# PSUM bank assignment and semaphores of the table and weight transposes, with the matching issue lag

A Trainium2 kernel in raw Bass, reviewed for correctness before it was run.

## The reference

~~~python
import numpy as np
import jax
import jax.numpy as jnp
def _softmax(x, axis=-1):
    return jax.nn.softmax(x, axis=axis)
def _gelu(x):
    return jax.nn.gelu(x, approximate=True)
def _silu(x):
    return jax.nn.silu(x)
def _sigmoid(x):
    return jax.nn.sigmoid(x)
def _layernorm(x, axis=-1, eps=1e-05):
    m = jnp.mean(x, axis=axis, keepdims=True)
    v = jnp.var(x, axis=axis, keepdims=True)
    return (x - m) / jnp.sqrt(v + eps)
def _scatter_add(tgt, idx, src, axis=0):
    return tgt.at[idx].add(src)
def _segment_sum(src, seg, n):
    return jax.ops.segment_sum(src, seg, n)
kernel_name = 'mk_gnn_preln_d2_gnn_r8_b52c8a'
def setup_inputs(seed: int=0):
    np.random.seed(seed)
    _w = jnp.asarray
    def _rec_inputs():
        import jax
        import jax.numpy as jnp
        _gk = jax.random.key(seed)
        x = -0.0003713 + 1 * jax.random.normal(jax.random.fold_in(_gk, 1), (6250, 128), jnp.float32)
        _s = jax.random.randint(jax.random.fold_in(_gk, 2), (50000,), 0, 6250, jnp.int32)
        _d = jax.random.randint(jax.random.fold_in(_gk, 3), (50000,), 0, 6250, jnp.int32)
        _loop = jnp.arange(6250, dtype=jnp.int32)
        src = jnp.concatenate([_s, _d, _loop])
        dst = jnp.concatenate([_d, _s, _loop])
        _o = jnp.argsort(dst, stable=True)
        src = src[_o]
        dst = dst[_o]
        edge_attr_128 = -4.0964e-05 + 1.00013 * jax.random.normal(jax.random.fold_in(_gk, 11), (106250, 128), jnp.float32)
        edge_weight = jax.random.uniform(jax.random.fold_in(_gk, 13), (106250,), jnp.float32, 0.0, 0.999999)
        return (x, src, dst, edge_attr_128, edge_weight)
    x, src, dst, edge_attr_128, edge_weight = _rec_inputs()
    def _L0_gnn_setup():
        import jax, jax.numpy as jnp
        import numpy as np
        N, E = (12500, 80000)
        D_IN, D_EDGE, D_OUT = (128, 128, 128)
        key = jax.random.key(seed)
        ks = jax.random.split(key, 7)
        x = jax.random.normal(ks[0], (N, D_IN), jnp.float32)
        src = jax.random.randint(ks[1], (E,), 0, N, dtype=jnp.int32)
        dst = jax.random.randint(ks[2], (E,), 0, N, dtype=jnp.int32)
        edge_index = jnp.stack([src, dst], axis=0)
        edge_weight = jax.random.uniform(ks[3], (E,), jnp.float32)
        edge_attr = jax.random.normal(ks[4], (E, D_EDGE), jnp.float32)
        W_msg = jax.random.normal(ks[5], (2 * D_IN + D_EDGE, D_OUT), jnp.float32) / jnp.sqrt(2.0 * D_IN + D_EDGE)
        W_self = jax.random.normal(ks[6], (D_IN, D_OUT), jnp.float32) / jnp.sqrt(float(D_IN))
        return {'x': x, 'edge_index': edge_index, 'edge_weight': edge_weight, 'edge_attr': edge_attr, 'W_msg': W_msg, 'W_self': W_self}
    _L0_gnn_all = _L0_gnn_setup()
    _L0_gnn_in = {k: v for k, v in _L0_gnn_all.items() if k in ('W_msg', 'W_self')}
    del _L0_gnn_all
    def _L1_gnn_setup():
        import jax, jax.numpy as jnp
        import numpy as np
        N = 6250
        E = 200000
        D_IN = 128
        D_HID = 128
        def _sage_conv(x, src, dst, W_l, b_l, W_r, num_nodes):
            msgs = x[src]
            agg = jax.ops.segment_sum(msgs, dst, num_segments=num_nodes)
            cnt = jax.ops.segment_sum(jnp.ones((src.shape[0],), x.dtype), dst, num_segments=num_nodes)
            mean = agg / jnp.maximum(cnt, 1.0)[:, None]
            return mean @ W_l.T + b_l + x @ W_r.T
        key = jax.random.key(seed)
        k_x, k_e, k1, k2, k3, k4 = jax.random.split(key, 6)
        x = jax.random.normal(k_x, (N, D_IN), dtype=jnp.float32)
        edge_index = jax.random.randint(k_e, (2, E), 0, N, dtype=jnp.int32)
        s1 = 1.0 / np.sqrt(D_IN)
        s2 = 1.0 / np.sqrt(D_HID)
        W1_l = jax.random.uniform(k1, (D_HID, D_IN), jnp.float32, -s1, s1)
        b1_l = jnp.zeros((D_HID,), jnp.float32)
        W1_r = jax.random.uniform(k2, (D_HID, D_IN), jnp.float32, -s1, s1)
        W2_l = jax.random.uniform(k3, (D_HID, D_HID), jnp.float32, -s2, s2)
        b2_l = jnp.zeros((D_HID,), jnp.float32)
        W2_r = jax.random.uniform(k4, (D_HID, D_HID), jnp.float32, -s2, s2)
        return {'x': x, 'edge_index': edge_index, 'W1_l': W1_l, 'b1_l': b1_l, 'W1_r': W1_r, 'W2_l': W2_l, 'b2_l': b2_l, 'W2_r': W2_r}
    _L1_gnn_all = _L1_gnn_setup()
    _L1_gnn_in = {k: v for k, v in _L1_gnn_all.items() if k in ('W1_l', 'b1_l', 'W1_r', 'W2_l', 'b2_l', 'W2_r')}
    del _L1_gnn_all
    return {'x': x, 'src': src, 'dst': dst, 'edge_attr_128': edge_attr_128, 'edge_weight': edge_weight, 'L0_gnn_W_msg': _L0_gnn_in['W_msg'], 'L0_gnn_W_self': _L0_gnn_in['W_self'], 'L1_gnn_W1_l': _L1_gnn_in['W1_l'], 'L1_gnn_b1_l': _L1_gnn_in['b1_l'], 'L1_gnn_W1_r': _L1_gnn_in['W1_r'], 'L1_gnn_W2_l': _L1_gnn_in['W2_l'], 'L1_gnn_b2_l': _L1_gnn_in['b2_l'], 'L1_gnn_W2_r': _L1_gnn_in['W2_r']}
def reference(x, src, dst, edge_attr_128, edge_weight, L0_gnn_W_msg, L0_gnn_W_self, L1_gnn_W1_l, L1_gnn_b1_l, L1_gnn_W1_r, L1_gnn_W2_l, L1_gnn_b2_l, L1_gnn_W2_r):
    import jax
    import jax.numpy as jnp
    def _L0_gnn_ref(x, edge_index, edge_weight, edge_attr, W_msg, W_self):
        import jax, jax.numpy as jnp
        import numpy as np
        N, E = (12500, 80000)
        D_IN, D_EDGE, D_OUT = (128, 128, 128)
        src, dst = (edge_index[0], edge_index[1])
        d = x.shape[1]
        W_i, W_j, W_e = (W_msg[:d], W_msg[d:2 * d], W_msg[2 * d:])
        h_i = x @ W_i
        h_j = x @ W_j
        msg = h_i[dst] + h_j[src] + edge_attr @ W_e
        msg = edge_weight[:, None] * msg
        agg = jax.ops.segment_sum(msg, dst, num_segments=x.shape[0])
        return agg + x @ W_self
    def _L1_gnn_ref(x, edge_index, W1_l, b1_l, W1_r, W2_l, b2_l, W2_r):
        import jax, jax.numpy as jnp
        import numpy as np
        N = 6250
        E = 200000
        D_IN = 128
        D_HID = 128
        def _sage_conv(x, src, dst, W_l, b_l, W_r, num_nodes):
            msgs = x[src]
            agg = jax.ops.segment_sum(msgs, dst, num_segments=num_nodes)
            cnt = jax.ops.segment_sum(jnp.ones((src.shape[0],), x.dtype), dst, num_segments=num_nodes)
            mean = agg / jnp.maximum(cnt, 1.0)[:, None]
            return mean @ W_l.T + b_l + x @ W_r.T
        src, dst = (edge_index[0], edge_index[1])
        num_nodes = x.shape[0]
        h = _sage_conv(x, src, dst, W1_l, b1_l, W1_r, num_nodes)
        h = jax.nn.relu(h)
        h = _sage_conv(h, src, dst, W2_l, b2_l, W2_r, num_nodes)
        return jax.nn.log_softmax(h, axis=-1)
    edge_index = jnp.stack([src, dst])
    h = jnp.maximum(_layernorm(x, axis=-1), 0.0)
    x = x + _L0_gnn_ref(h, edge_index, edge_weight, edge_attr_128, L0_gnn_W_msg, L0_gnn_W_self)
    h = jnp.maximum(_layernorm(x, axis=-1), 0.0)
    x = x + _L1_gnn_ref(h, edge_index, L1_gnn_W1_l, L1_gnn_b1_l, L1_gnn_W1_r, L1_gnn_W2_l, L1_gnn_b2_l, L1_gnn_W2_r)
    return x
_drawn_inputs = setup_inputs
def setup_inputs(seed=0):
    import zlib
    import numpy as np
    out = dict(_drawn_inputs(seed))
    spreads = {'L1_gnn_b1_l': (0.0, 0.8), 'L1_gnn_b2_l': (0.0, 0.613)}
    factors = {'L1_gnn_W1_l': 2.858, 'L1_gnn_W2_l': 2.669}
    for name, (base, spread) in spreads.items():
        noise = np.random.default_rng([zlib.crc32(name.encode()), seed]).standard_normal(out[name].shape)
        drawn = base * np.exp(spread * noise) if base else spread * noise
        out[name] = jnp.asarray(drawn.astype(out[name].dtype))
    for name, factor in factors.items():
        out[name] = (out[name] * factor).astype(out[name].dtype)
    return out
~~~

## The kernel before

This version passed the check below.

Parts that the change does not touch are left out, as marked.

~~~python
from contextlib import ExitStack
import numpy as np
import concourse.bass as bass
from concourse import mybir
from concourse.alu_op_type import AluOpType as ALU
F32 = mybir.dt.float32
I32 = mybir.dt.int32
F32R = mybir.dt.float32r
BF16 = mybir.dt.bfloat16
U8 = mybir.dt.uint8
ACT = mybir.ActivationFunctionType
AX = mybir.AxisListType
N = 6250
E = 106250
D = 128
NB = 49
NP = NB * 128
NT = 831
EP = NT * 128
NV = 277
PADN = 6252
LEADW = 64
FAR = 30000
NWC = 13
NCAND = 18
NG = 70
EPS = 1e-5
ND = 3
NPR = 7
NCOV = 6
NU = 3
NK = 4
NDG = 2
NVS = 2
VB = 8
BG = 38
BM = 34
NPQ = 6
KW = BM // 4
NKW = 13 - KW
PARTS = ((0, 7), (7, NWC))
NMW = 32 * (NB - BM)
START0 = 0
G0 = 1
GE = 6
SUB = 8
LEAD = 1
GAPS = (5, 5, 6, 4, 4, 6)
EVERY = 3
SPACE = 3
WM = 2.2
MEND = 30
UC = 0.37
UF = 0.3
PACE = 12
NX = (5, 4)
AHEAD = 3
NDEN = 27
KPAD = 83424
START1 = 4
LAG = {
    "block_sum.dve": -6, "hot.dve": -2, "block_norm.dve": -3, "count.act": 1,
    "give.act": -1, "block_mix.act": 3, "load_q.dve": 3, "block_mix.dve": 1,
    "count.pe": 1, "load_group.sp": 5, "load_group.dve": 1, "flip_weights.dve": 1, "node_counts.dve": 1,
    "node_counts.sp": 5,
}
LAG2 = {
    "gather_sum.dve": -8, "split.dve": 2, "gather_sum.pe": 1, "give.act": -1,
    "gather1.act": -2, "gather.dve": 1, "give_r.dve": -2, "gather_sum.act": -1, "gather1.pe": -1,
    "give.pe": 1,
}
QG = 7
NJ = 4
NR = 3
def spread(n):
    f = min(max(n / N, 0.0), 1.0)
    return 6.0 * (2 * 50000 * f * (1 - f)) ** 0.5 + 60
def node_span(e0, e1):
    lo = 0
    while lo < N and 17 * (lo + 1) + spread(lo + 1) <= e0:
        lo += 1
    hi = lo
    while hi < NP and 17 * hi - spread(hi) <= e1:
        hi += 1
    return lo, hi
def cover_blocks():
    out = []
    for g in range(NG):
        lo, hi = node_span(1536 * g, min(1536 * g + 1535, EP - 1))
        hi = min(hi, PADN + 4)
        out.append((lo // 128, min((hi + 127) // 128, NB)))
    out[-1] = (out[-1][0], NB)
    return out
def cand_start(w):
    return int(min(max((68 * w - 996) // 128, 0), NT - NCAND))
CI, CIO, CI32, CP, CP32, CDUM, CTHR, CN0, CT0, CLB, CUB, CC1, CC2 = np.cumsum(
    [0, 128, 128, 32, 1, 1, 1, NWC, 2 * NWC, NWC, 1, 1, NWC]).tolist()
NCON = CC2 + NWC
KA, KB, KF, KL, KG, KH, KC = np.cumsum([0, 832, 831, 3, 3, 1, 1]).tolist()
NIDX = 2 * NT + NV + NG
NCHK = KC + NWC * NCAND
def constants():
    p = np.arange(128)
    c = np.zeros((128, NCON), np.float32)
    c[:, CI:CI + 128] = np.eye(128)
    c[:, CIO:CIO + 128] = np.arange(128)
    c[:, CI32:CI32 + 32] = np.arange(32)
    c[:, CP] = p
    c[:, CP32] = p % 32
# ... lines 110 to 125 left out
    return c
def layout(x, src, dst, ea, ew, wm, ws, w1l, b1, w1r, w2l, b2, w2r):
    pad = EP - E
    srcp = np.concatenate([src, np.zeros(pad, np.int32)])
    dstp = np.concatenate([dst, np.full(pad // 2, PADN, np.int32), np.full(pad - pad // 2, PADN + 2, np.int32)])
    ewp = np.concatenate([ew, np.zeros(pad, np.float32)])
# ... lines 132 to 157 left out
    return {
# ... lines 159 to 168 left out
        "wts": np.concatenate([ws, wm[0:D], wm[D:2 * D], wm[2 * D:], w1l.T, w1r.T, w2l.T, w2r.T], 1),
        "bia": np.ascontiguousarray(np.broadcast_to(np.concatenate([b1, b2])[None], (128, 2 * D))),
    }
def build(nc, A, out):
    ctx = ExitStack()
    def sb(name, shape, dt, where=ctx):
        return where.enter_context(nc.sbuf_tensor(name, shape, dt))
    def sem(name):
        return ctx.enter_context(nc.semaphore(name))
    def dram(name, shape, dt):
        return nc.dram_tensor(name, shape, dt, kind="Internal").ap()
# ... lines 180 to 190 left out
    with ctx:
        ps = [ctx.enter_context(nc.psum_tensor(f"ps{i}", [128, 512], F32)) for i in range(4)]
        pc = ctx.enter_context(nc.psum_tensor("pc", [128, 4, 512], F32))
# ... lines 194 to 196 left out
        W = sb("W", [128, 8, D], F32)
# ... lines 198 to 207 left out
        tm = sb("tm", [128, 2, 7], F32)
        ident = con[:, CI:CI + 128]
        iota = con[:, CIO:CIO + 128]
        ip = ps[3][:, :].bitcast(BF16)[:, 0:128]
# ... lines 212 to 220 left out
        OH = sb("OH", [128, 2, NCOV, 128], F32)
# ... lines 222 to 229 left out
        H = sb("H", [128, NB, D], F32)
# ... lines 231 to 237 left out
        JW = sb("JW", [128, 2, 2, 8, 98], BF16)
# ... lines 239 to 271 left out
        AB = sb("AB", [128, 2, 257], F32)
# ... lines 273 to 331 left out
        def common_dve(e):
# ... lines 333 to 337 left out
            cand = chk[:, KC:KC + NWC * NCAND].rearrange("p (k c) -> p k c", c=NCAND)
            link(e, e.tensor_tensor(cnd[:, :, :], cand, thr.unsqueeze(2).broadcast_to([128, NWC, NCAND]), ALU.is_lt))
            link(e, e.tensor_reduce(cnt[:, :], cnd[:, :, :], AX.X, ALU.add))
            link(e, e.scalar_tensor_tensor(c1f[:, :], cnt[:, :], -1.0, con[:, CT0:CT0 + NWC], ALU.add, ALU.add))
# ... lines 342 to 379 left out
            def positions(part):
                k0, k1 = PARTS[part]
                n = k1 - k0
                e.wait_ge(s_rf[part], 16 * n)
                link(e, e.tensor_tensor(rcm[:, k0:k1, :], rows[:, k0:k1, :],
                                        thr[:, k0:k1].unsqueeze(2).broadcast_to([128, n, 128]), ALU.is_lt))
                link(e, e.tensor_reduce(cnt[:, k0:k1], rcm[:, k0:k1, :], AX.X, ALU.add))
                link(e, e.scalar_tensor_tensor(c1f[:, k0:k1], c1f[:, k0:k1], 128.0, cnt[:, k0:k1], ALU.mult, ALU.add))
                if part == 0:
                    e.tensor_scalar(pos[:, k0:k1], c1f[:, k0:k1], 2.0, None, ALU.mult).then_inc(s_pos, 1)
                else:
                    e.tensor_scalar(pos[:, k0:KW], c1f[:, k0:KW], 2.0, None, ALU.mult)
                    e.tensor_scalar(pos[:, KW:NWC], c1f[:, KW:NWC], 3.0, None, ALU.mult).then_inc(s_pos, 1)
            stats(0)
# ... lines 394 to 420 left out
        def common_pool(e):
            e.wait_ge(s_c1, 1)
            for part, (k0, k1) in enumerate(PARTS):
                for k in range(k0, k1):
                    e.indirect_dma_start(rows[:, k, :], None, A["dsr"], bass.IndirectOffsetOnAxis(c1i[:, k:k + 1], 0))\
                        .then_inc(s_rf[part], 16)
# ... lines 427 to 443 left out
        def turns():
# ... lines 445 to 450 left out
            def edge_steps(table, acc, width, first):
# ... lines 452 to 467 left out
                steps += [
                    ("dve", lambda e, t: e.tensor_copy(sdf[:, :], sdt[:, 1:2])),
                    ("dve", lambda e, t: e.tensor_scalar(sdg[:, :], ident, sdf[:, 0:1], None, ALU.mult)),
                    ("pe", lambda e, t: e.matmul(ps[0][:, 0:128], ones[:, :], sdg[:, :], start=True, stop=True)),
                    ("dve", lambda e, t: e.tensor_scalar(sel[:, :], ps[0][:, 0:128], sdf[:, 0:1], None, ALU.is_equal)),
# ... lines 473 to 485 left out
            def flip(o, t):
                return ("pe", lambda e, b: e.transpose(ps[2][:, 128 * o:128 * o + 128], t, ident))
            def mm(o, n, lhs, rhs, start, stop):
                return ("pe", lambda e, b: e.matmul(ps[3][:, o:o + n], lhs, rhs, start=start, stop=stop,
# ... lines 490 to 554 left out
        def general(me):
            def run(e):
# ... lines 557 to 567 left out
                def body(g, n, steps, i):
                    for s, (who, f) in enumerate(steps):
                        if who == me:
# ... lines 571 to 574 left out
                            if who == "pool":
# ... lines 576 to 578 left out
                                e.wait_ge(s_pd[g], i * (16 * own) + 16 * nth)
                                e.sem_inc(s_go[steps[(s + 1) % len(steps)][0]], 16)
                            elif s + 1 < len(steps):
                                ins.then_inc(s_go[steps[s + 1][0]], 16)
                            elif n == 1:
                                ins.then_inc(s_go[groups[g + 1][1][0][0] if g + 1 < len(groups) else "sp"], 16)
                            else:
                                ins.then_inc(s_go[steps[0][0]], 16)
                for g, (n, steps) in enumerate(groups):
                    if any(who == me for who, _ in steps):
                        if n == 1:
                            body(g, n, steps, 0)
                        else:
                            with e.Fori(0, n) as i:
                                body(g, n, steps, i)
                    if n > 1 and steps[0][0] == me and groups[g + 1][1][0][0] != me:
                        e.wait_ge(s_go[me], 16)
                        e.sem_clear(s_go[me])
                        e.sem_inc(s_go[groups[g + 1][1][0][0]], 16)
                if me == "sp":
                    e.wait_ge(s_go[me], 16)
            return run
        tasks = []
        nt = [0]
        def task(name, **parts):
            for who, part in parts.items():
                for i, f in enumerate(part if isinstance(part, list) else [part]):
                    tasks.append((nt[0] + lag.get(name + "." + who, 0) + i * lag.get(name, 0), who, f))
        def tick():
            nt[0] += 1
        lag = dict(LAG)
        cover = cover_blocks()
        first = [min(g for g in range(NG) if cover[g][0] <= b < cover[g][1]) for b in range(NB)]
        final = [max(g for g in range(NG) if cover[g][0] <= b < cover[g][1]) for b in range(NB)]
        assert max(final[b] - first[b] + 1 for b in range(NB)) <= NCOV
        NGP = final[BM - 1] + 1
        GQ0 = first[BM]
        NGQ = NG - GQ0
        thr = con[:, CTHR:CTHR + NWC]
        s_ga = [sem(f"s_ga{i}") for i in range(ND)]
        s_ea = [sem(f"s_ea{i}") for i in range(ND)]
        s_eq = [sem(f"s_eq{i}") for i in range(2)]
        s_xt = [sem(f"s_xt{i}") for i in range(3)]
        s_xs = [sem(f"s_xs{i}") for i in range(3)]
        s_cs = [sem(f"s_cs{i}") for i in range(2)]
        s_gs = [sem(f"s_gs{i}") for i in range(3)]
        s_rr = [sem(f"s_rr{i}") for i in range(2)]
        s_one, s_sw, s_p1, s_pe, s_oh, s_p2, s_ab, s_tr, s_tb, s_li0, s_rd, s_x1, s_q2, s_r2 = [
            sem(n) for n in ("s_one", "s_sw", "s_p1", "s_pe", "s_oh", "s_p2", "s_ab", "s_tr", "s_tb", "s_li0", "s_rd",
                             "s_x1", "s_q2", "s_r2")]
        s_iv, s_tab, s_tt, s_te, s_cn, s_cr, s_jr, s_cm, s_ce, s_sq1, s_q1, s_qe, s_mm = [
            sem(n) for n in ("s_iv", "s_tab", "s_tt", "s_te", "s_cn", "s_cr", "s_jr", "s_cm", "s_ce", "s_sq1", "s_q1",
                             "s_qe", "s_mm")]
        s_t1, s_t2, s_t4, s_t5, s_t6, s_t7 = [sem(f"s_t{i}") for i in (1, 2, 4, 5, 6, 7)]
        s_h, s_pt, s_pv, s_pr, s_pq = [sem(n) for n in ("s_h", "s_pt", "s_pv", "s_pr", "s_pq")]
        reader = {}
        def hand(bank, reads, value):
            before = reader.get(bank)
            reader[bank] = (reads, value)
            def wait(e):
                if before:
                    e.wait_ge(*before)
            return wait
        def group_tiles(g):
            return min(12, NT - 12 * g)
        def stored(e, ring, turns_):
            n = len(ring)
            for k in range(n):
                mine = [m for m in turns_ if m % n == k]
                if mine:
                    e.wait_ge(ring[k], 16 * (max(mine) // n + 1))
        def slots(e):
            e.wait_ge(s_li, 48)
            base = dix[:, NT:NT + NV]
            e.tensor_tensor(drel[:, :].rearrange("p (v j) -> p v j", j=3),
                            dix[:, 0:NT].rearrange("p (v j) -> p v j", j=3),
                            base.unsqueeze(2).broadcast_to([128, NV, 3]), ALU.subtract)
            e.tensor_scalar(rowid[:, :], dix[:, NT + NV:NT + NV + NG], con[:, CP32:CP32 + 1], None, ALU.add)
            link(e, e.tensor_copy(i128[:, :], iota))
            e.tensor_copy(ps[3][:, 0:64], i128[:, :].bitcast(F32))
            e.memset(Dq[:, :, :, 128:129], 1.0)
            link(e, e.memset(Dt[:, :, :, 256:257], 1.0))
            e.sem_inc(s_one, 1)
        def windows(e):
            e.wait_ge(s_wf, 16 * NWC)
            def field(c, out, f):
                f(out[:, 0:KW, :], winr[:, :, :, c], 0)
                link(e, f(out[:, KW:NWC, :], wewr[:, :, :, c], KW))
            def halves(t):
                return t.rearrange("p k (h s) -> p k h s", h=2)
            node0 = con[:, CN0:CN0 + 2 * NWC].rearrange("p (k h) -> p k h", h=2)
            field(1, wdl, lambda o, t, k: e.tensor_tensor(
                halves(o), halves(t),
                node0[:, k:k + o.shape[1], :].unsqueeze(3).broadcast_to([128, o.shape[1], 2, 64]), ALU.subtract))
            field(0, rows, lambda o, t, k: e.tensor_scalar(o, t, 7, None, ALU.arith_shift_right))
            link(e, e.scalar_tensor_tensor(wky[:, :, :], wdl[:, :, :], -1.0, wdl[:, :, :], ALU.add, ALU.mult))
            link(e, e.scalar_tensor_tensor(rcm[:, :, :], wky[:, :, :], 512.0, rows[:, :, :], ALU.mult, ALU.add))
            link(e, e.scalar_tensor_tensor(rcm[:, :, :], wdl[:, :, :], float(NB), rcm[:, :, :], ALU.mult, ALU.add))
            field(0, rows, lambda o, t, k: e.tensor_scalar(o, t, 127, None, ALU.bitwise_and))
            link(e, e.tensor_copy(wky[:, :, :], rows[:, :, :]))
            e.sem_inc(s_tab, 1)
        def node_counts(e):
            here = rows[:, :, 0:64].bitcast(F32)
            for j in range(4):
                h = 64 * (j // 2)
                link(e, e.tensor_scalar(here, wdl[:, :, h:h + 64], float(j % 2), None, ALU.is_equal))
                link(e, e.tensor_reduce(cnq[:, :, j], here, AX.X, ALU.add))
            e.sem_inc(s_cn, 1)
        def cnt_out(e):
            e.wait_ge(s_cn, 1)
            e.dma_start(cnt_d.rearrange("(k p j) o -> p k (j o)", p=128, j=4), cnq).then_inc(s_cr, 16)
            e.wait_ge(s_cr, 16)
            e.dma_start(cn49, cnt_d[0:NP, :].rearrange("(b p) o -> b (p o)", p=128)).then_inc(s_cr, 16)
        def flip_tables(i):
            src, dst = ((rcm, keyT), (wky, remT))[i % 2]
            k0 = 4 * (i // 2)
            n = min(4, NWC - k0)
            bank = hand(2, s_te, i + 1)
            def pe(e):
                if i == 0:
                    e.wait_ge(s_tab, 1)
                bank(e)
                for k in range(n):
                    last = e.transpose(ps[2][:, 128 * k:128 * k + 128], src[:, k0 + k, :], ident)
                last.then_inc(s_tt, 1)
            def act(e):
                e.wait_ge(s_tt, i + 1)
                c = min(128 * n, 32 * NB - 128 * k0)
                e.activation(dst[:, 128 * k0:128 * k0 + c, :],
                             ps[2][:, 0:c].unsqueeze(2).broadcast_to([128, c, 2]), ACT.Copy).then_inc(s_te, 1)
            task("flip_tables", pe=pe, act=act)
        def flip_weights():
            bank = hand(2, s_te, 9)
            def pe(e):
                bank(e)
                for k in range(NKW):
                    a, z = max(32 * BM - 128 * (KW + k), 0), min(32 * NB - 128 * (KW + k), 128)
                    o = 128 * (KW + k) + a - 32 * BM
                    last = e.transpose(ps[2][:, o:o + z - a], wewr[a:z, k, :, 2].bitcast(F32), ident[a:z, a:z])
                last.then_inc(s_tt, 1)
            def dve(e):
                T = [128, NMW, 2]
                e.wait_ge(s_tt, 9)
                link(e, e.tensor_copy(wp[:, 0, :, :], ps[2][:, 0:NMW].unsqueeze(2).broadcast_to(T)))
                link(e, e.tensor_tensor(wre[:, :], ps[2][:, 0:NMW], wp[:, 0, :, 0], ALU.subtract))
                e.sem_inc(s_te, 1)
                link(e, e.tensor_copy(wp[:, 1, :, :], wre[:, :].unsqueeze(2).broadcast_to(T)))
                link(e, e.tensor_tensor(wre[:, :], wre[:, :], wp[:, 1, :, 0], ALU.subtract))
                link(e, e.tensor_copy(wp[:, 2, :, :], wre[:, :].unsqueeze(2).broadcast_to(T)))
            task("flip_weights", pe=pe, dve=dve)
        def flip_counts():
            bank = hand(2, s_iv, 1)
            def pe(e):
                e.wait_ge(s_cr, 32)
                bank(e)
                e.transpose(ps[2][:, 0:NB], cn49, ident[0:NB, 0:NB]).then_inc(s_tt, 1)
            def dve(e):
                e.wait_ge(s_tt, 10)
                link(e, e.tensor_scalar(invc[:, :], ps[2][:, 0:NB], 1.0, None, ALU.max))
                e.sem_inc(s_iv, 1)
                link(e, e.reciprocal(invc[:, :], invc[:, :]))
            task("flip_counts", pe=pe, dve=dve)
        def edge_rows(e, dst, s, g, sems):
            for v in range(group_tiles(g) // 3):
                e0 = 1536 * g + 384 * v
                e.dma_start(dst[:, s, 3 * v:3 * v + 3, :],
                            A["ea"][e0:e0 + 384, :].rearrange("(p j) f -> p j f", j=3)).then_inc(sems[s], 16)
        def slot_weights(e, S, s, g):
            n = group_tiles(g)
            T = [128, n, 32]
            link(e, e.tensor_tensor(S[:, s, 0:n, :], con[:, CI32:CI32 + 32].unsqueeze(1).broadcast_to(T),
                                    drel[:, 12 * g:12 * g + n].unsqueeze(2).broadcast_to(T), ALU.is_equal))
            return e.tensor_tensor(S[:, s, 0:n, :], S[:, s, 0:n, :],
                                   ew[:, 12 * g:12 * g + n].unsqueeze(2).broadcast_to(T), ALU.mult)
        def load_group(g):
            s = g % ND
            def sp(e):
                if g >= ND:
                    e.wait_ge(s_p1, g - ND + 1)
                edge_rows(e, Dt[:, :, :, 128:256], s, g, s_ea)
            def pool(e):
                if g == 0:
                    e.wait_ge(s_hst, 16 * 7)
                    e.wait_ge(s_li, 48)
                if g >= ND:
                    e.wait_ge(s_p1, g - ND + 1)
                for t in range(group_tiles(g)):
                    c = 12 * g + t
                    e.indirect_dma_start(Dt[:, s, t, 0:128], None, h_d, bass.IndirectOffsetOnAxis(idx[:, c:c + 1], 0))\
                        .then_inc(s_ga[s], 16)
            def dve(e):
                if g >= ND:
                    e.wait_ge(s_p1, g - ND + 1)
                slot_weights(e, Sw, s, g).then_inc(s_sw, 1)
            task("load_group", sp=sp, pool=pool, dve=dve)
        def level1(g):
            s = g % ND
            nw = group_tiles(g) // 3
            bank = hand(0, s_pe, g + 1)
            def pe(e):
                if g == 0:
# ... lines 780 to 782 left out
                e.wait_ge(s_sw, g + 1)
                bank(e)
                for j in range(3):
                    for i in range(nw):
# ... lines 787 to 790 left out
            def act(e):
                e.wait_ge(s_p1, g + 1)
                gone = [b for b in range(BM) if first[b] <= g - NPR]
                if gone:
                    assert all(final[b] < g for b in gone)
                    e.wait_ge(s_p2, seq[gone[-1]] + 1)
                e.activation(Pt[0:32 * nw, g % NPR, :], ps[0][0:32 * nw, 0:257], ACT.Copy).then_inc(s_pe, 1)
            task("level1", pe=pe, act=act)
        def load_q(x):
            s = x % 2
            def sp(e):
                if x >= 2:
                    e.wait_ge(s_q1, x - 1)
                edge_rows(e, Dq[:, :, :, 0:128], s, GQ0 + x, s_eq)
            def dve(e):
                if x >= 2:
                    e.wait_ge(s_q1, x - 1)
                slot_weights(e, Sq, s, GQ0 + x).then_inc(s_sq1, 1)
            task("load_q", sp=sp, dve=dve)
        def level1_q(x):
            s = x % 2
            g = GQ0 + x
            nw = group_tiles(g) // 3
            bank = hand(0, s_qe, x + 1)
            def pe(e):
                e.wait_ge(s_eq[s], 64 * (x // 2) + 16 * nw)
                e.wait_ge(s_sq1, x + 1)
                bank(e)
                for j in range(3):
                    for i in range(nw):
                        t = 3 * i + j
                        last = e.matmul(ps[0][32 * i:32 * i + 32, 0:129], Sq[:, s, t, :], Dq[:, s, t, :],
                                        start=(j == 0), stop=(j == 2), skip_group_check=True)
                last.then_inc(s_q1, 1)
            def act(e):
                e.wait_ge(s_q1, x + 1)
                gone = [b for b in range(BM, NB) if first[b] <= g - NPQ]
                if gone:
                    assert all(final[b] < g for b in gone)
                    e.wait_ge(s_p2, seq[gone[-1]] + 1)
                e.activation(Pq[0:32 * nw, x % NPQ, :], ps[0][0:32 * nw, 0:129], ACT.Copy).then_inc(s_qe, 1)
            task("level1_q", pe=pe, act=act)
        seq = {}
        def block_sum(b):
            n = len(seq)
            seq[b] = n
            gs = range(first[b], final[b] + 1)
            bank = hand(1, s_ab, n + 1)
            width, off = (257, 0) if b < BM else (129, 128)
            def rows_in(g):
# ... lines 841 to 849 left out
            def pe(e):
# ... lines 851 to 853 left out
                else:
                    e.wait_ge(s_qe, final[b] - GQ0 + 1)
                bank(e)
                for i, g in enumerate(gs):
                    r = rows_in(g)
# ... lines 859 to 862 left out
            def act(e):
                e.wait_ge(s_p2, n + 1)
                if n >= 2:
                    e.wait_ge(s_tr, n - 1)
                    e.wait_ge(s_rd, n - 1)
                e.activation(AB[:, n % 2, off:257], ps[1][:, 0:width], ACT.Copy).then_inc(s_ab, 1)
            def sp(e):
                if n >= 3:
# ... lines 871 to 874 left out
        def block_flip(b):
            flipped.add(b)
            n = seq[b]
            bank = hand(1, s_tb, n + 1)
            if b >= BM:
                hand(2, s_tb, n + 1)
            def pe(e):
                if n == 0:
                    e.wait_ge(s_ln, 7)
                e.wait_ge(s_ab, n + 1)
                bank(e)
                for o, t in enumerate((AB[:, n % 2, 0:128], AB[:, n % 2, 128:256], H[:, b, :])):
                    if o or b < BM:
                        last = e.transpose(ps[1][:, 128 * o:128 * o + 128], t, ident)
                last.then_inc(s_tr, 1)
            def act(e):
                if n >= 2:
                    e.wait_ge(s_li0, n - 1)
                if b >= BM:
                    e.wait_ge(s_mm, 7 * (b - BM + 1))
                    e.activation(Tb[:, n % 2, 0:128].rearrange("p (w h d) -> p w h d", h=2, d=2), in_order(ps[2][:, 0:128]),
                                 ACT.Copy)
                    e.wait_ge(s_tr, n + 1)
                    e.activation(Tb[:, n % 2, 128:384], ps[1][:, 128:384], ACT.Copy).then_inc(s_tb, 1)
                else:
                    e.wait_ge(s_tr, n + 1)
                    e.activation(Tb[:, n % 2, :], ps[1][:, 0:384], ACT.Copy).then_inc(s_tb, 1)
            task("block_flip", pe=pe, act=act)
        def block_mix(b):
            n = seq[b]
            i = n % 2
            bank = hand(0, s_rd, n + 1)
            def pe(e):
                if n == 0:
                    e.wait_ge(s_lw, 32)
                e.wait_ge(s_tb, n + 1)
                bank(e)
                T = Tb[:, i, :]
                e.matmul(ps[0][:, 0:256], T[:, 256:384], W[:, 0:2, :].rearrange("p k f -> p (k f)"), start=True,
# ... lines 914 to 982 left out
        def give(L, b):
            m = len(turn_of)
            turn_of[L, b] = m
            bank = hand(1, s_pv, m + 1)
            def pe(e):
                e.wait_ge(s_h, m + 1)
                bank(e)
                e.transpose(ps[1][:, 384:512], ht[:, m % 3, :], ident).then_inc(s_pt, 1)
            def act(e):
                e.wait_ge(s_h, m + 1)
                e.dma_start((g1_d, g2_d)[L][128 * b:128 * b + 128, :], ht[:, m % 3, :]).then_inc(s_gs[m % 3], 16)
                e.wait_ge(s_pt, m + 1)
                if m >= 2:
                    e.wait_ge(s_pr, m - 1)
                e.activation(hT[:, m % 2, :], ps[1][:, 384:512], ACT.Copy).then_inc(s_pv, 1)
            task("give", pe=pe, act=act)
        def give_r(L, b):
            m = turn_of[L, b]
            o = (0, 2)[L]
            bank = hand(o, s_pq, m + 1)
            def pe(e):
                e.wait_ge(s_pv, m + 1)
                bank(e)
                e.matmul(ps[o][:, 256:384], hT[:, m % 2, :], W[:, 5 + 2 * L, :], start=True, stop=True)\
                    .then_inc(s_pr, 1)
# ... lines 1008 to 1027 left out
        def every(t, n):
            t = t.rearrange("p (c two) -> p c two", two=2)
            return t.unsqueeze(1).broadcast_to([128, n, t.shape[1], 2])
        def each(t, n):
            return t.unsqueeze(2).broadcast_to([128, t.shape[1], n, 2])
        def hot(i):
            k, mine = octs[i]
            def dve(e):
                if i == 0:
                    e.wait_ge(s_te, 8)
                R = Rt[:, i // 2 % NR, :, :]
                if i % 2 == 0:
                    if i >= 2 * NR:
                        e.wait_ge(s_cm, 2 * (i - 2 * NR + 2))
                    link(e, e.tensor_tensor(pairs(R), every(ip[:, 0:128], 16), each(remT[:, 8 * k:8 * k + 16, :], 64),
                                            ALU.is_equal))
                if i >= NJ:
                    e.wait_ge(s_cm, 2 * (i - NJ + 1))
                J = Jt[:, i % NJ, :, :]
                found = e.tensor_tensor(pairs(J), every(ip[:, 0:98], 8), each(keyT[:, 8 * k:8 * k + 8, :], 49),
                                        ALU.is_equal)
                if mine:
                    m = k - 4 * BM
                    link(e, found)
                    if m >= 2:
                        e.wait_ge(s_cm, 2 * (octs.index((k - 2, True)) + 1))
                    if m % 4 == 0:
                        pair = wp[:, :, 8 * m:8 * m + 32, :].rearrange("p a w two -> p a (w two)").bitcast(F32)
                        link(e, e.tensor_copy(ps[3][:, 256:352].rearrange("p (a w) -> p a w", w=32), pair))
                    for part, to in ((1, JW[:, m % 2, 0, :, :]), (2, JW[:, m % 2, 1, :, :]), (0, J)):
                        found = e.tensor_tensor(pairs(to), pairs(J), each(wpp[:, part, 8 * (m % 4):8 * (m % 4) + 8, :], 49),
                                                ALU.mult)
                found.then_inc(s_jr, 1)
            task("hot", dve=dve)
        def count(t):
            i, v = parts[t]
            k, mine = octs[i]
# ... lines 1065 to 1067 left out
            def pe(e):
                e.wait_ge(s_jr, i + 1)
                if t >= 2:
                    e.wait_ge(s_ce, t - 1)
                for j in range(4):
                    w = 4 * v + j
# ... lines 1074 to 1076 left out
                    for a, J in enumerate(products):
                        for h in range(2):
                            slot = slice(64 * h, 64 * h + 64)
                            to = pc[:, 2 * (t % 2) + h, 128 * j:128 * j + 128].rearrange("p (d q) -> p d q", d=2)
                            last = e.matmul(to[:, :, 0:NB], Rt[slot, i // 2 % NR, w + 8 * (i % 2), :],
                                            J[slot, :].rearrange("p (d q) -> p d q", d=2),
                                            start=(a == 0), stop=(a == len(products) - 1))
                last.then_inc(s_cm, 1)
            def act(e):
                if i % 4 == 0 and not mine and n >= 2:
                    e.wait_ge(s_cs[n % 2], 16 * (n // 2))
                e.wait_ge(s_cm, t + 1)
                if mine and b > BM:
                    e.wait_ge(s_mm, 7 * (b - BM))
                o = 16 * (k % 4) + 8 * v
                dst = (Mt if mine else Cb[:, n % 2, :, :]).rearrange("p q (h c) -> p h q c", h=2)[:, :, :, o:o + 8]
                src = pc[:, 2 * (t % 2):2 * (t % 2) + 2, :].rearrange("p h (c q) -> p h q c", c=8)[:, :, 0:NB, :]
                e.activation(dst, src, ACT.Copy).then_inc(s_ce, 1)
            def sp(e):
                e.wait_ge(s_ce, t + 1)
                e.dma_start(c_d[b], Cb[:, n % 2, :, :]).then_inc(s_cs[n % 2], 16)
            if i % 4 == 3 and v == 1 and not mine:
                task("count", pe=pe, act=act, sp=sp)
            else:
                task("count", pe=pe, act=act)
        def all_counts(e):
            for k in range(2):
                e.wait_ge(s_cs[k], 16 * len(range(k, BG, 2)))
        def weigh(b, j):
            bank = hand(2, s_iv, 1) if j == 0 else None
            def pe(e):
                if j == 0:
                    bank(e)
                    e.wait_ge(s_ce, 2 * (octs.index((4 * b + 3, True)) + 1))
                    if b == BM:
                        e.wait_ge(s_ln, 7)
                for q in range(7 * j, 7 * j + 7):
                    last = e.matmul(ps[2][:, 0:128], H[:, q, :], Mt[:, q, :], start=(q == 0), stop=(q == NB - 1))
                last.then_inc(s_mm, 1)
            task("weigh", pe=pe)
        def in_order(t):
# ... lines 1118 to 1130 left out
        NQG = NB // QG
        late_q = list(range((BM - 6) // 7, (BM - 1) // 7 + 1))
        QO = [[q for q in range(NQG) if q not in late_q] + late_q]
# ... lines 1134 to 1139 left out
        NCK = len(chunks)
        NI = NQG * NCK
# ... lines 1142 to 1147 left out
        HALF = ((0, 4), (4, 7))
        groups = list(range(first[BG], NG)) if BG < NB else []
        NGG = len(groups)
# ... lines 1151 to 1155 left out
        unit_by = [("act", "dve")[t % 2] for t in range(4 * NI)]
        unit_nth = [unit_by[:t + 1].count(unit_by[t]) for t in range(4 * NI)]
        def unit_done(e, t):
            e.wait_ge(s_kv if unit_by[t] == "dve" else s_ka, unit_nth[t])
# ... lines 1160 to 1172 left out
        def cast(t):
# ... lines 1174 to 1176 left out
            def go(e):
                if t < NK:
                    e.wait_ge(s_mm, 7 * (NB - BM))
                    e.wait_ge(s_q1, NGQ)
                    e.wait_ge(s_p2, max(seq[b] for b in range(BM, NB)) + 1)
                e.wait_ge(s_u[i % NU], 16 * (i // NU + 1))
# ... lines 1183 to 1186 left out
                if unit_by[t] == "dve":
                    e.tensor_copy(dst, src).then_inc(s_kv, 1)
                else:
                    e.activation(dst, src, ACT.Copy).then_inc(s_ka, 1)
            task("cast", **{unit_by[t]: go})
        def split_load(L, x):
            n = 7 * L + x
            j = QO[L][x]
            def sp(e):
                if n == 0:
                    all_counts(e)
                    e.wait_ge(s_q1, NGQ)
                stored(e, s_gs, [turn_of[L, b] for b in range(7 * j, 7 * j + 7)])
                if n >= 2:
# ... lines 1201 to 1204 left out
        def split(L, x):
# ... lines 1206 to 1208 left out
            def free(e):
                e.wait_ge(s_s7[n % 2], 16 * (n // 2 + 1))
                if L == 0:
                    e.wait_ge(s_tr, max(seq[b] for b in range(7 * j, 7 * j + 7)) + 1)
                    e.wait_ge(s_mm, 7 * (NB - BM))
                else:
                    e.wait_ge(s_dm, 2 * (unit_at[NCK - 1, QO[0].index(j)] + 1))
            def act(e):
                free(e)
                e.activation(hi[:, sl, :], sp7[:, n % 2, :, :], ACT.Copy).then_inc(s_hl, 1)
            def dve(e):
                free(e)
# ... lines 1221 to 1224 left out
        def dense(t):
# ... lines 1226 to 1231 left out
            def pe(e):
# ... lines 1233 to 1235 left out
                if x == 0 and t % 2 == 0:
                    if k == 0:
                        e.wait_ge(s_ce, len(parts))
                    if k >= AHEAD:
                        e.wait_ge(s_ge, k - AHEAD + 1)
# ... lines 1241 to 1260 left out
        def gather(L, x):
# ... lines 1262 to 1265 left out
            T = [128, n, 32]
# ... lines 1267 to 1294 left out
        def gather1(L, x):
# ... lines 1296 to 1309 left out
            def act(e):
# ... lines 1311 to 1316 left out
                elif L == 1:
                    e.wait_ge(s_g2, NB - BG)
                e.activation(Pg[0:32 * nw, x % NPR, :], ps[0][0:32 * nw, 0:D], ACT.Copy).then_inc(s_ge1, 1)
            task("gather1", pe=pe, act=act)
        gll = {}
        def gather_sum(L, b):
# ... lines 1323 to 1346 left out
            def act(e):
                e.wait_ge(s_g2, y + 1)
                if y >= 2:
                    e.wait_ge(s_ll, gll[y - 2])
                e.activation(gT[:, y % 2, :], ps[1][:, 0:D], ACT.Copy).then_inc(s_gv, 1)
            task("gather_sum", dve=dve, pe=pe, act=act)
        terms = {}
# ... lines 1354 to 1356 left out
        def load_terms(L, bs, kind):
# ... lines 1358 to 1364 left out
            def sp(e):
# ... lines 1366 to 1368 left out
                if n < 2 and L == 0:
                    e.wait_ge(s_p2, NB)
                    e.wait_ge(s_mm, 7 * (NB - BM))
                b0, b1 = 128 * bs[0], 128 * bs[-1] + 128
                e.dma_start(rl[:, slot, 0:len(bs), :], blocks((r1_d, r2_d)[L][b0:b1, :])).then_inc(s_rl[slot], 16)
# ... lines 1374 to 1378 left out
        def apply_w(L, b):
# ... lines 1380 to 1396 left out
            def pe(e):
# ... lines 1398 to 1401 left out
                if m == 0:
                    e.wait_ge(s_ce, len(parts))
                if m >= 2:
                    e.wait_ge(s_y, m - 1)
# ... lines 1406 to 1728 left out
NAMES = ["x", "src", "dst", "edge_attr_128", "edge_weight", "L0_gnn_W_msg", "L0_gnn_W_self", "L1_gnn_W1_l",
         "L1_gnn_b1_l", "L1_gnn_W1_r", "L1_gnn_W2_l", "L1_gnn_b2_l", "L1_gnn_W2_r"]
def kernel(**inputs):
# ... lines 1732 to 1735 left out
    A = {k[3:]: nc.dram_tensor(k, v.shape, mybir.dt.from_np(v.dtype), kind="ExternalInput").ap()
         for k, v in arrays.items()}
    out = nc.dram_tensor("out", (N, D), F32, kind="ExternalOutput").ap()
# ... lines 1739 to 1742 left out
~~~

## The change

The eight table transposes used to share PSUM bank `ps[2]`, so each had to wait for the ScalarE copy of the one before it. They now alternate between `ps[2]` and `ps[0]`, letting TensorE fill one bank while ScalarE empties the other. The weight flip reports its PSUM reads on its own semaphore `s_tw`, because it no longer has to follow the eighth table copy. Its VectorE part is issued one tick later to suit the new timing.

~~~diff
--- before.py
+++ after.py
@@ -60,9 +60,9 @@
 START1 = 4
 LAG = {
     "block_sum.dve": -6, "hot.dve": -2, "block_norm.dve": -3, "count.act": 1,
     "give.act": -1, "block_mix.act": 3, "load_q.dve": 3, "block_mix.dve": 1,
-    "count.pe": 1, "load_group.sp": 5, "load_group.dve": 1, "flip_weights.dve": 1, "node_counts.dve": 1,
+    "count.pe": 1, "load_group.sp": 5, "load_group.dve": 1, "flip_weights.dve": 2, "node_counts.dve": 1,
     "node_counts.sp": 5,
 }
 LAG2 = {
     "gather_sum.dve": -8, "split.dve": 2, "gather_sum.pe": 1, "give.act": -1,
@@ -625,10 +625,10 @@
         s_rr = [sem(f"s_rr{i}") for i in range(2)]
         s_one, s_sw, s_p1, s_pe, s_oh, s_p2, s_ab, s_tr, s_tb, s_li0, s_rd, s_x1, s_q2, s_r2 = [
             sem(n) for n in ("s_one", "s_sw", "s_p1", "s_pe", "s_oh", "s_p2", "s_ab", "s_tr", "s_tb", "s_li0", "s_rd",
                              "s_x1", "s_q2", "s_r2")]
-        s_iv, s_tab, s_tt, s_te, s_cn, s_cr, s_jr, s_cm, s_ce, s_sq1, s_q1, s_qe, s_mm = [
-            sem(n) for n in ("s_iv", "s_tab", "s_tt", "s_te", "s_cn", "s_cr", "s_jr", "s_cm", "s_ce", "s_sq1", "s_q1",
+        s_iv, s_tab, s_tt, s_te, s_tw, s_cn, s_cr, s_jr, s_cm, s_ce, s_sq1, s_q1, s_qe, s_mm = [
+            sem(n) for n in ("s_iv", "s_tab", "s_tt", "s_te", "s_tw", "s_cn", "s_cr", "s_jr", "s_cm", "s_ce", "s_sq1", "s_q1",
                              "s_qe", "s_mm")]
         s_t1, s_t2, s_t4, s_t5, s_t6, s_t7 = [sem(f"s_t{i}") for i in (1, 2, 4, 5, 6, 7)]
         s_h, s_pt, s_pv, s_pr, s_pq = [sem(n) for n in ("s_h", "s_pt", "s_pv", "s_pr", "s_pq")]
         reader = {}
@@ -692,24 +692,25 @@
         def flip_tables(i):
             src, dst = ((rcm, keyT), (wky, remT))[i % 2]
             k0 = 4 * (i // 2)
             n = min(4, NWC - k0)
-            bank = hand(2, s_te, i + 1)
+            o = (2, 0)[i % 2]
+            bank = hand(o, s_te, i + 1)
             def pe(e):
                 if i == 0:
                     e.wait_ge(s_tab, 1)
                 bank(e)
                 for k in range(n):
-                    last = e.transpose(ps[2][:, 128 * k:128 * k + 128], src[:, k0 + k, :], ident)
+                    last = e.transpose(ps[o][:, 128 * k:128 * k + 128], src[:, k0 + k, :], ident)
                 last.then_inc(s_tt, 1)
             def act(e):
                 e.wait_ge(s_tt, i + 1)
                 c = min(128 * n, 32 * NB - 128 * k0)
                 e.activation(dst[:, 128 * k0:128 * k0 + c, :],
-                             ps[2][:, 0:c].unsqueeze(2).broadcast_to([128, c, 2]), ACT.Copy).then_inc(s_te, 1)
+                             ps[o][:, 0:c].unsqueeze(2).broadcast_to([128, c, 2]), ACT.Copy).then_inc(s_te, 1)
             task("flip_tables", pe=pe, act=act)
         def flip_weights():
-            bank = hand(2, s_te, 9)
+            bank = hand(2, s_tw, 1)
             def pe(e):
                 bank(e)
                 for k in range(NKW):
                     a, z = max(32 * BM - 128 * (KW + k), 0), min(32 * NB - 128 * (KW + k), 128)
@@ -720,9 +721,9 @@
                 T = [128, NMW, 2]
                 e.wait_ge(s_tt, 9)
                 link(e, e.tensor_copy(wp[:, 0, :, :], ps[2][:, 0:NMW].unsqueeze(2).broadcast_to(T)))
                 link(e, e.tensor_tensor(wre[:, :], ps[2][:, 0:NMW], wp[:, 0, :, 0], ALU.subtract))
-                e.sem_inc(s_te, 1)
+                e.sem_inc(s_tw, 1)
                 link(e, e.tensor_copy(wp[:, 1, :, :], wre[:, :].unsqueeze(2).broadcast_to(T)))
                 link(e, e.tensor_tensor(wre[:, :], wre[:, :], wp[:, 1, :, 0], ALU.subtract))
                 link(e, e.tensor_copy(wp[:, 2, :, :], wre[:, :].unsqueeze(2).broadcast_to(T)))
             task("flip_weights", pe=pe, dve=dve)
~~~

## The check

The check is the build for the chip, then a run in the instruction-level simulator with its race detector on. The run must end, and the outputs must be finite and agree with the reference within bounds. The ways it can end:

A. it passes
B. a data race: two accesses to the same memory (SBUF, PSUM or DRAM) that nothing orders, a PSUM bank conflict among them
C. a semaphore race: a wait that different increments can meet, or an increment or clear that is not ordered with a wait and can change what the wait sees
D. deadlock or hang: instructions wait on each other for ever, whether the build finds the cycle, the simulator stops, or the run times out
E. NaN or inf turns up in an output or on the way
F. wrong values: finite, but they differ from the reference by more than the check allows
G. a read of memory that was never written or still holds another tile's data, or an access out of bounds
H. the build refuses the kernel: no space, an operand or instruction that the hardware rules do not allow, or a check of the builder such as low-precision accumulation
I. the chip stops the program with an error

## The review, before the run

**Bank 2 (`ps[2]`).** Tables i = 0, 2, 4, 6 register `hand(2, s_te, i + 1)`, which leaves values 1, 3, 5, 7.
- Table 2 waits for `s_te` ≥ 1, table 4 for 3 and table 6 for 5.
- `flip_weights` then waits for `s_te` ≥ 7. ScalarE raises `s_te` in table order, so 7 means table 6, the last bank-2 user, has been copied out.
- Table 7 may still be draining, but it sits in `ps[0]`, a different bank. ScalarE and VectorE reading at once therefore do not collide.
- `flip_counts` inherits `(s_tw, 1)`. `e.sem_inc(s_tw, 1)` follows two linked VectorE instructions that hold every read of `ps[2][:, 0:NMW]`; later splits use only `wre` and `wp`. Safe.

**Bank 0 (`ps[0]`).** This is new sharing with `level1`, `level1_q`, `block_mix`, `give_r` and `gather1`, all of which go through `hand(0, ...)`.
- Odd tables leave `s_te` values 2, 4, 6, 8. The next bank-0 user waits on the last such value, and an odd table waits on whoever read the bank before it.
- This holds only if trace order equals TensorE program order. In `LAG` the sole `.pe` entry is `count.pe`, and `count` writes `pc`. Bank-0 tasks traced under `LAG` therefore keep trace order, provided ticks only grow.
- A use of `ps[0]` in the common phase by VectorE would be covered by `e.wait_ge(s_tab, 1)` in table 0.

**Semaphore counts.**
- `s_te` now has one producer, ScalarE, with eight increments. The visible waits are at most 8, including `e.wait_ge(s_te, 8)` in `hot`.
- Keeping the old ninth increment on VectorE would have been unsafe, since `flip_weights` can now finish before table 7's copy. The separate `s_tw` removes that.
- `s_tt` still comes only from TensorE: 1 to 8 for the tables, 9 for the weights, 10 for the counts.
- No visible wait needs `s_te` ≥ 9 after the change. The visible semaphores are below the 256 on the core, of which some are reserved.

**Lost ordering.** `flip_weights.dve` used to imply that table 7's copy was done. `hot` waits for 8 by itself before reading `keyT` and `remT`. Reads of `rcm` and `wky` by TensorE are still covered by `s_tt` ≥ 9. `node_counts` overwrites `rows`, which no transpose reads.

**Written bits and shapes.** Each transpose is complete in itself, and `level1_q` visibly opens with `start=(j == 0)`. `level1` reads `ps[0][0:32 * nw, 0:257]`; its elided matmuls are unchanged and already had to restart accumulation on a reused bank. Both banks are `[128, 512]` F32. The widest table write is 4 × 128 = 512 columns. For i = 6 and 7, n = 1 and c = min(128, 1568 − 1536) = 32, so the read stays inside what was written. Values and dtypes are unchanged.

**Deadlock.** `flip_tables` and `level1` have no lag on TensorE or ScalarE, so both engines meet them in the same order. If a `block_mix` owned bank 0, the wait would be on `s_rd`, the same dependency `level1` already carries.

**Least trusted place:** `"flip_weights.dve": 2`. With the flip traced at tick T, its VectorE part now sits at T+2. Two things must stay behind it.
- `flip_counts.dve` has lag 0. If it were traced at T+1, it would come first and wait for `s_tt` ≥ 10. TensorE would be waiting for `s_tw`, which that same VectorE queue would raise later: a deadlock. `flip_counts` needs the `cnt_out` round trip, whose `node_counts.sp` lag is 5, and `invc` is not urgent, so a wide gap is likely.
- A `hot` task with `mine` has lag −2. Traced at T+3 it would land at T+1 and read `wp` before it is written. An ordinary `hot` there does not read `wp`.

The schedule that fixes these ticks is not shown. The one-tick move looks fitted to it, and every visible bank and count closes.

Chances: A 0.79, B 0.04, C 0.02, D 0.08, E 0.01, F 0.02, G 0.03, H 0.01, I 0.00.

Forecast: A.

## The result

The version passed the check. It also gave the right result on a Trainium2 chip.

## An earlier try

An earlier version of this change failed with a semaphore race:

~~~text
SemaphoreRace: DVE (I-21945) increments semaphore 172:s_te from 8 to 9 and is not ordered after PE (I-5528)'s wait for it >= 8, which can be met by Activation (I-1937) (incremented it to 8) and also by this update: on hardware the wait may pass after either.
~~~

From that version to this one:

~~~diff
--- before.py
+++ after.py
@@ -620,20 +620,20 @@
         s_eq = [sem(f"s_eq{i}") for i in range(2)]
         s_xt = [sem(f"s_xt{i}") for i in range(3)]
         s_xs = [sem(f"s_xs{i}") for i in range(3)]
         s_cs = [sem(f"s_cs{i}") for i in range(2)]
         s_gs = [sem(f"s_gs{i}") for i in range(3)]
         s_rr = [sem(f"s_rr{i}") for i in range(2)]
         s_one, s_sw, s_p1, s_pe, s_oh, s_p2, s_ab, s_tr, s_tb, s_li0, s_rd, s_x1, s_q2, s_r2 = [
             sem(n) for n in ("s_one", "s_sw", "s_p1", "s_pe", "s_oh", "s_p2", "s_ab", "s_tr", "s_tb", "s_li0", "s_rd",
                              "s_x1", "s_q2", "s_r2")]
-        s_iv, s_tab, s_tt, s_te, s_cn, s_cr, s_jr, s_cm, s_ce, s_sq1, s_q1, s_qe, s_mm = [
-            sem(n) for n in ("s_iv", "s_tab", "s_tt", "s_te", "s_cn", "s_cr", "s_jr", "s_cm", "s_ce", "s_sq1", "s_q1",
+        s_iv, s_tab, s_tt, s_te, s_tw, s_cn, s_cr, s_jr, s_cm, s_ce, s_sq1, s_q1, s_qe, s_mm = [
+            sem(n) for n in ("s_iv", "s_tab", "s_tt", "s_te", "s_tw", "s_cn", "s_cr", "s_jr", "s_cm", "s_ce", "s_sq1", "s_q1",
                              "s_qe", "s_mm")]
         s_t1, s_t2, s_t4, s_t5, s_t6, s_t7 = [sem(f"s_t{i}") for i in (1, 2, 4, 5, 6, 7)]
         s_h, s_pt, s_pv, s_pr, s_pq = [sem(n) for n in ("s_h", "s_pt", "s_pv", "s_pr", "s_pq")]
         reader = {}
         def hand(bank, reads, value):
             before = reader.get(bank)
             reader[bank] = (reads, value)
             def wait(e):
                 if before:
@@ -703,32 +703,32 @@
                     last = e.transpose(ps[o][:, 128 * k:128 * k + 128], src[:, k0 + k, :], ident)
                 last.then_inc(s_tt, 1)
             def act(e):
                 e.wait_ge(s_tt, i + 1)
                 c = min(128 * n, 32 * NB - 128 * k0)
                 e.activation(dst[:, 128 * k0:128 * k0 + c, :],
                              ps[o][:, 0:c].unsqueeze(2).broadcast_to([128, c, 2]), ACT.Copy).then_inc(s_te, 1)
             task("flip_tables", pe=pe, act=act)
         def flip_weights():
-            bank = hand(2, s_te, 9)
+            bank = hand(2, s_tw, 1)
             def pe(e):
                 bank(e)
                 for k in range(NKW):
                     a, z = max(32 * BM - 128 * (KW + k), 0), min(32 * NB - 128 * (KW + k), 128)
                     o = 128 * (KW + k) + a - 32 * BM
                     last = e.transpose(ps[2][:, o:o + z - a], wewr[a:z, k, :, 2].bitcast(F32), ident[a:z, a:z])
                 last.then_inc(s_tt, 1)
             def dve(e):
                 T = [128, NMW, 2]
                 e.wait_ge(s_tt, 9)
                 link(e, e.tensor_copy(wp[:, 0, :, :], ps[2][:, 0:NMW].unsqueeze(2).broadcast_to(T)))
                 link(e, e.tensor_tensor(wre[:, :], ps[2][:, 0:NMW], wp[:, 0, :, 0], ALU.subtract))
-                e.sem_inc(s_te, 1)
+                e.sem_inc(s_tw, 1)
                 link(e, e.tensor_copy(wp[:, 1, :, :], wre[:, :].unsqueeze(2).broadcast_to(T)))
                 link(e, e.tensor_tensor(wre[:, :], wre[:, :], wp[:, 1, :, 0], ALU.subtract))
                 link(e, e.tensor_copy(wp[:, 2, :, :], wre[:, :].unsqueeze(2).broadcast_to(T)))
             task("flip_weights", pe=pe, dve=dve)
         def flip_counts():
             bank = hand(2, s_iv, 1)
             def pe(e):
                 e.wait_ge(s_cr, 32)
                 bank(e)
~~~

## Which parts matter

Each of these was run through the same check:

- the change without its part at lines 708 to 711 (from `ps[2][:, 0:c].unsqueeze(2).broadcast_to([128, c, 2]), ACT.Copy).then_i`) of the kernel before: failed with a data race ("PsumBankConflict: PSUM bank conflict (core 0): PE WRITE(ps2) and the earlier Activation READ(ps2) both use PSUM bank 2, partitions 0-31, and nothing orders them: the earlier instruction is Activation instruction #58 and engine PE is only synchronized with Activation instructions through #57. Two engines may not access one 2048-byte PSUM bank within the same 32-partition quadrant at the same time, reads included and whether or not their bytes overlap (here partitions 0-127 on Activation and 0-127 on PE): the bank is one single-ported RAM per partition and")
- the change without its part at lines 724 to 724 (from `e.sem_inc(s_te, 1)`) of the kernel before: failed with a semaphore race ("SemaphoreRace: DVE (I-21945) increments semaphore 172:s_te from 8 to 9 and is not ordered after PE (I-5528)'s wait for it >= 8, which can be met by Activation (I-1937) (incremented it to 8) and also by this update: on hardware the wait may pass after either.")

## Why

The table flips now use two PSUM banks, and three things had to move together: the wait chain, the addresses and the count.

**The wait chain.** `bank = hand(o, s_te, i + 1)` gives each bank its own chain.
- Bank 2 holds tables 0, 2, 4, 6 and leaves `s_te` values 1, 3, 5, 7. Bank 0 holds tables 1, 3, 5, 7 and leaves 2, 4, 6, 8.
- Table 2 waits for 1, table 4 for 3 and table 6 for 5. Tables 3, 5 and 7 wait for 2, 4 and 6 unless another user of `ps[0]` is traced between two of them, which the printed code does not show; then they wait for that user's reader. `flip_weights` waits for 7, which is table 6, the last table in its bank.
- The next user of bank 0 after table 7 waits for 8. A threshold up to 8 names one particular copy because ScalarE raises `s_te` in table order and no other engine's increment can come before the eighth.

**The addresses.** The transpose and the copy must both use `ps[o]`.
- One run left out the part at lines 708 to 711. By the diff that part holds two edits: the copy's source `ps[o][:, 0:c]` and `hand(2, s_tw, 1)`.
- The result was a `PsumBankConflict` on bank 2 between a PE write and an earlier Activation read, with PE synchronized only through the Activation instruction just before that read.
- The old source explains it. An odd table's copy reads `ps[2]`, while the next even table's transpose into `ps[2]` waits only for the copy before that one; table 2, for instance, waits for 1 while table 1's copy reports 2.
- The other edit left out would make `flip_counts` wait for `s_te` ≥ 9 with only eight increments. The run stopped at the conflict, so that effect was not seen.

**The count.** Both the earlier try and the run without line 724 kept VectorE's `e.sem_inc(s_te, 1)`, and both got the same `SemaphoreRace`.
- Of the printed hand-overs, only table 7's leaves `(s_te, 8)`, so the PE wait for ≥ 8 in the message is most likely that of the next bank-0 user.
- With the split, `flip_weights` starts at `s_te` = 7. VectorE could then raise the count to 8 while ScalarE was still reading table 7 out of `ps[0]`, and PE could overwrite that bank.
- In the kernel before, all eight tables shared bank 2, so `flip_weights` waited for 8 and its increment could only be the ninth. The shared counter became unsafe because of the bank split, with its own line unchanged.
- `e.sem_inc(s_tw, 1)` together with `hand(2, s_tw, 1)` removes the second producer. `flip_counts` now waits for `s_tw` ≥ 1, raised after the two linked instructions that read `ps[2][:, 0:NMW]`.

Leaving `hand(2, ...)` for the odd tables would have kept all eight in bank 2's serial chain, which still orders the tables among themselves, but `ps[0]` would not be registered: the next bank-0 user would not wait for an odd table's copy through `hand`, nor an odd table for an earlier reader of bank 0. Not run.

**Kept safe.** `hot` waits for `s_te` ≥ 8 itself. `s_tt` still counts 1 to 8, then 9 and 10, all from PE. The widest write is 512 fp32 columns, one bank.

**Not settled.** No run isolates `"flip_weights.dve": 2`. The pass shows that this placement neither hangs nor reads `wp` early; whether the former value 1 would also pass, and what either costs in time, is not run. Which task owns the PE wait for 8 is not shown either.

## On a chip

This version also gave the right result on a Trainium2 chip, which is one schedule of real engine timings; the ordering under other timings rests on the race detector and the waits in the code. The Trainium skill's page "PSUM — Partial Sum Buffer" says the hardware does not arbitrate a bank collision and that colliding reads mostly return wrong data, so these waits are what protects the banks. No timing is shown, so any gain from alternating the banks is open.

## The review in hindsight

The forecast was right, and the step that decided it was working out the thresholds per bank: 1, 3, 5, 7 and 2, 4, 6, 8. From these the review concluded "Keeping the old ninth increment on VectorE would have been unsafe, since `flip_weights` can now finish before table 7's copy." The earlier try and the run without line 724 failed in just that way.

The review also tied the copy's bank to its chain when it noted that table 7 sits in `ps[0]` and that ScalarE and VectorE therefore do not collide. The conflict in the run with the old copy source shows what that agreement is worth.

Its least trusted place was the lag of `flip_weights.dve`, with 0.08 on a deadlock. It named two concrete orders that would break, and said that the schedule fixing the ticks was not shown. The pass closes both for this schedule. No real flaw stands out.

## What to carry to other kernels

When a buffer is split over two banks, recompute every semaphore threshold per bank: a waiter that used to need the last increment may now start one earlier. Then look for any other engine that increments the same semaphore, since its increment may now stand in for the one a waiter means; give it its own semaphore, and change the increment and the wait together. Check that the writer, the reader and the wait chain all name the same bank for every trip.
